# A change to a kernel

A Trainium2 kernel in Tile. Each change is traced through the code before it is run; then its result is given, and at the end why.

## The inputs

The reference program's inputs, by name, type and shape:

~~~text
x: float32 [8, 16, 256, 256]
L0_conv_weights: float32 [3, 3, 16, 8, 16]
L1_conv_base_weight: float32 [16, 16, 9, 9]
L1_conv_spline_weight: float32 [16, 16, 9, 9, 8]
L1_conv_spline_scaler: float32 [16, 16, 9, 9]
L1_conv_bias_weight: float32 [16]
L2_conv_Wq: float32 [256, 256]
L2_conv_bq: float32 [256]
L2_conv_Wk: float32 [256, 256]
L2_conv_bk: float32 [256]
L2_conv_Wv: float32 [256, 256]
L2_conv_bv: float32 [256]
L3_conv_weight: float32 [16, 16, 3, 3]
~~~

## The kernel

This version passes the check below. Parts that the changes do not touch are left out, as marked.

~~~python
from contextlib import ExitStack
import numpy as np
import concourse.bass as bass
import concourse.tile as tile
from concourse import mybir
from concourse._compat import with_exitstack
F32 = mybir.dt.float32
AF = mybir.ActivationFunctionType
ALU = mybir.AluOpType
AX = mybir.AxisListType
PSUM = bass.MemoryType.PSUM
DRAM = bass.MemoryType.DRAM
B, C, H, W = 8, 16, 256, 256
P = 128
# ... lines 15 to 31 stand in the diff
        "group": (lo[:, None] // 2 == lo[None, :] // 2) / 16.0,
        "same_lo": lo[:, None] == lo[None, :],
        "ones": np.ones((P, P)),
        "mean": np.full((P, P), 1.0 / P),
# ... lines 36 to 44 stand in the diff
    at = 0
    cols = []
    for name, a in parts.items():
        a = np.asarray(a, np.float32)
        _CONST[name] = (at, a.shape[1])
        at += a.shape[1]
        cols.append(a)
    return np.ascontiguousarray(np.concatenate(cols, 1))
def _ident3():
    a = np.zeros((R3 + 2, C, 3, C, R3), np.float32)
    for c in range(C):
        for r in range(R3):
            a[r + 1, c, 1, c, r] = 1.0
    return a.reshape(P, 3 * C * R3)
def _embedding():
    n = 256
    pos = np.arange(C * n, dtype=np.float32)[:, None]
    step = np.float32(-(np.log(10000.0) / n))
    div = np.exp(np.arange(0, n, 2, dtype=np.float32) * step).astype(np.float32)
    ang = (pos * div).astype(np.float32)
    emb = np.zeros((C * n, n), np.float32)
    emb[:, 0::2] = np.sin(ang)
    emb[:, 1::2] = np.cos(ang)
    emb = emb.reshape(C, 2, P, 2, 8, 16)
# ... lines 69 to 81 stand in the diff
    main = np.zeros((8, C, 9, 3, 8, C), np.float32)
    edge = np.zeros((8, C, 9, 3, 2, 2, C), np.float32)
    for ro in range(8):
        for dh in range(3):
            ri = ro + dh - 1
            if 0 <= ri < 8:
                main[ri, :, :, :, ro] = bt[:, :, dh]
    edge[7, :, :, :, 0, 0] = bt[:, :, 0]
    edge[0, :, :, :, 1, 1] = bt[:, :, 2]
    main = main.reshape(P, 9 * 3 * P)
    edge = edge.reshape(P, 9 * 3 * 64)
    b1 = np.tile(bias, 8).reshape(P, 1)
    qk = np.concatenate([wq.T, wk.T], 1).reshape(2, P, 512).transpose(1, 0, 2)
    v = wv.T.reshape(2, P, 256).transpose(1, 0, 2)
    bqk = np.broadcast_to(np.concatenate([bq, bk]), (P, 512))
    b2v = bv.reshape(2, P).T
    l3 = np.zeros((R3 + 2, C, 3, C, R3), np.float32)
    for dh in range(3):
        for dw in range(3):
            for ro in range(R3):
                l3[ro + dh, :, dw, :, ro] = w3[:, :, 2 - dh, 2 - dw].T
    l3 = l3.reshape(P, 3 * C * R3)
    made = dict(l0=l0, sw=sw, sc=sc, main=main, edge=edge, b1=b1, qk=qk, v=v, bqk=bqk, b2v=b2v, l3=l3)
    return {k: np.ascontiguousarray(a, np.float32) for k, a in made.items()}
class _Net:
    def __init__(self, ctx, tc, d, out):
        self.tc, self.nc, self.d, self.out = tc, tc.nc, d, out
        self.const = ctx.enter_context(tc.tile_pool(name="const", bufs=1))
        self.dram = ctx.enter_context(tc.tile_pool(name="scratch", bufs=1, space=DRAM))
        nc = self.nc
        nc.scalar.preload_act_table_set("natural_log_exp_and_others")
        n = d["consts"].shape[1]
# ... lines 114 to 119 stand in the diff
    def rstd(self, pool, var, name):
        nc = self.nc
        n = var.shape[1]
        v = pool.tile([P, n], F32, name=f"{name}_v")
        nc.vector.tensor_scalar(v, var, EPS, None, ALU.add)
        r = pool.tile([P, n], F32, name=f"{name}_r")
        nc.scalar.activation(r, v, AF.Ln)
        nc.scalar.activation(r, r, AF.Exp, scale=-0.5)
        t = pool.tile([P, n], F32, name=f"{name}_t")
        nc.vector.tensor_tensor(t, r, r, ALU.mult)
        nc.vector.tensor_tensor(t, t, v, ALU.mult)
        nc.vector.tensor_scalar(t, t, -0.5, 1.5, ALU.mult, ALU.add)
        nc.vector.tensor_tensor(r, r, t, ALU.mult)
        return r
    def combine(self, pool, psum, avg, mean, var, name):
        nc = self.nc
        n = mean.shape[1]
        ps = psum.tile([P, n], F32, name=f"{name}_pm", tag="gn")
        nc.tensor.matmul(ps, avg, mean, start=True, stop=True)
        m = pool.tile([P, n], F32, name=f"{name}_m")
        nc.vector.tensor_copy(m, ps)
        e = pool.tile([P, n], F32, name=f"{name}_e")
        nc.vector.tensor_tensor(e, mean, m, ALU.subtract)
        nc.vector.tensor_tensor(e, e, e, ALU.mult)
        nc.vector.tensor_tensor(e, e, var, ALU.add)
        ps2 = psum.tile([P, n], F32, name=f"{name}_pv", tag="gn")
        nc.tensor.matmul(ps2, avg, e, start=True, stop=True)
        return m, self.rstd(pool, ps2, name)
    def by_channel(self, pool, psum, m, r, name, sel="same_lo"):
        nc = self.nc
        dg = pool.tile([P, 2, 8], F32, name=f"{name}_dg_{sel}")
        nc.vector.tensor_scalar(dg[:, 0, :], self.k["hi8"], m, None, ALU.mult)
        nc.vector.tensor_scalar(dg[:, 1, :], self.k["hi8"], r, None, ALU.mult)
        ps = psum.tile([P, 2, 8], F32, name=f"{name}_pb_{sel}", tag="gn")
        nc.tensor.matmul(ps, self.k[sel], dg, start=True, stop=True)
        out = self.const.tile([P, 2, 8], F32, name=f"{name}_bc_{sel}")
        nc.vector.tensor_copy(out, ps)
        return out
    def stats_bc(self, st, name, sels=("same_lo",)):
        nc, tc = self.nc, self.tc
        with tc.tile_pool(name=f"{name}_sb", bufs=1) as pool, tc.tile_pool(
            name=f"{name}_ps", bufs=1, space=PSUM
        ) as psum:
            mv = pool.tile([P, 2], F32, name=f"{name}_mv")
            nc.vector.bn_aggr(mv, st.rearrange("p n s -> p (n s)"))
            m, r = self.combine(pool, psum, self.k["pair"], mv[:, 0:1], mv[:, 1:2], name)
            return [self.by_channel(pool, psum, m, r, name, sel) for sel in sels]
    def stats0(self):
        nc, tc = self.nc, self.tc
        x = self.d["x"].rearrange("b c h w -> (b c) (h w)")
        n, cols = 16, 4096
        with tc.tile_pool(name="s0", bufs=3) as pool, tc.tile_pool(name="s0s", bufs=1) as one:
            st = one.tile([P, n * 8, 6], F32, name="st0")
            for i in range(n):
                t = pool.tile([P, cols], F32, name="xs")
# ... lines 175 to 352 stand in the diff
            while todo or going:
                if todo and turn % APART == 0:
                    going.append(one_tile(todo.pop(0)))
                turn += 1
                going = [g for g in going if next(g, "end") != "end"]
            return stats
    def layer1(self, bc, bc8, images=range(B), strips=range(16)):
        nc, tc = self.nc, self.tc
        with ExitStack() as st:
            one = st.enter_context(tc.tile_pool(name="l1_one", bufs=1))
            tw = one.tile([P, 4, 3, 2, C], F32, name="tw")
            wm = one.tile([P, 3, 4, 2 * C], F32, name="wm")
            we = one.tile([P, 3, 2, 2 * C], F32, name="we")
            with tc.tile_pool(name="l1_w", bufs=1) as pool:
                sw = pool.tile([P, 9, 9 * C], F32, name="sw")
                nc.sync.dma_start(out=sw.rearrange("p m f -> p (m f)"), in_=self.d["sw"])
                sc = pool.tile([P, 9, 9 * C], F32, name="sc")
                nc.sync.dma_start(out=sc.rearrange("p m f -> p (m f)"), in_=self.d["sc"])
                main = pool.tile([P, 9, 3 * P], F32, name="main")
                nc.sync.dma_start(out=main.rearrange("p m f -> p (m f)"), in_=self.d["main"])
                edge = pool.tile([P, 9, 3 * 64], F32, name="edge")
                nc.sync.dma_start(out=edge.rearrange("p m f -> p (m f)"), in_=self.d["edge"])
                nc.vector.tensor_tensor(sw, sw, sc, ALU.mult)
                ws = pool.tile([P, 3, 3, C], F32, name="ws")
                wf = ws.rearrange("p h w o -> p (h w o)")
                nc.vector.tensor_reduce(wf, sw.rearrange("p m f -> p f m"), AX.X, ALU.add)
                nc.vector.tensor_scalar(wf, wf, 1.0 / 6.0, None, ALU.mult)
# ... lines 380 to 383 left out
                nc.vector.tensor_reduce(
                    wm.rearrange("p w q m -> p (w q m)"), main.rearrange("p m f -> p f m"), AX.X, ALU.add
                )
                nc.vector.tensor_reduce(
                    we.rearrange("p w q m -> p (w q m)"), edge.rearrange("p m f -> p f m"), AX.X, ALU.add
                )
            nc.scalar.preload_act_table_set("silu_and_others")
            io = st.enter_context(tc.tile_pool(name="l1_io", bufs=2))
            mid = st.enter_context(tc.tile_pool(name="l1_mid", bufs=2))
            psum = st.enter_context(tc.tile_pool(name="l1_ps", bufs=4, space=PSUM))
            b1 = one.tile([P, 1], F32, name="b1")
            nc.sync.dma_start(out=b1, in_=self.d["b1"])
            sd = one.tile([P, 8], F32, name="sd")
            nc.vector.tensor_scalar(sd, bc8[:, 1, :], 1.0 / GRID_H, None, ALU.mult)
            bd = one.tile([P, 8], F32, name="bd")
            nc.vector.tensor_tensor(bd, bc8[:, 0, :], sd, ALU.mult)
            bz = one.tile([P, 8], F32, name="bz")
            nc.vector.tensor_tensor(bz, bc[:, 0, :], bc[:, 1, :], ALU.mult)
            nc.vector.tensor_scalar(bz, bz, -1.0, None, ALU.mult)
            nc.vector.tensor_scalar(bd, bd, -1.0, self.k["centre"], ALU.mult, ALU.add)
            two = one.tile([P, 1], F32, name="two")
            nc.vector.memset(two, 2.0)
            def bases(pool, out, d):
                shape = list(d.shape)
                h = pool.tile(shape, F32, name="h")
                nc.scalar.activation(h, d, AF.Relu, bias=two, scale=-1.0)
                e = pool.tile(shape, F32, name="e")
                nc.vector.tensor_scalar(e, d, 1.0, 1.0, ALU.min, ALU.subtract)
                nc.scalar.activation(h, h, AF.Square)
                g = pool.tile(shape, F32, name="g")
                nc.scalar.activation(g, e, AF.Square, scale=2.0)
                nc.vector.scalar_tensor_tensor(h, d, 2.0, h, ALU.subtract, ALU.mult)
                nc.vector.tensor_tensor(g, g, e, ALU.mult)
                nc.vector.tensor_tensor(out, g, h, ALU.subtract)
            d0 = one.tile([P, 1], F32, name="d0")
            nc.scalar.activation(d0, self.k["centre"], AF.Abs)
            z0 = one.tile([P, 1], F32, name="z0")
            bases(one, z0, d0)
            zrow = one.tile([P, WP], F32, name="zrow")
            nc.vector.tensor_copy(zrow, z0.to_broadcast([P, WP]))
            ring = []
            for i in range(4):
                t = one.tile([P, 8, 2, WP], F32, name=f"bases{i}")
                for col in (0, WP - 1):
                    nc.vector.tensor_copy(
                        t[:, :, :, col : col + 1].rearrange("p r k o -> p (r k) o"),
                        z0.unsqueeze(1).to_broadcast([P, 16, 1]),
                    )
                ring.append(t)
            sring = []
            for i in range(4):
                s = one.tile([P, 2, WP], F32, name=f"silu{i}")
                nc.vector.memset(s, 0.0)
                sring.append(s)
            stats = self.const.tile([P, 8, 16, 6], F32, name="st2")
            def features(b, j):
                i = b * 16 + j
                t = ring[i % 4]
                x = self.x1[j, b]
                res = io.tile([P, 2, W], F32, name="res1", bufs=4)
                nc.sync.dma_start(
                    out=res.rearrange("p k w -> p (k w)"), in_=x.rearrange("c r k w -> r c (k w)")
                )
                for half in range(2):
                    rs = slice(half * 4, half * 4 + 4)
                    d = io.tile([P, 4, 2, W], F32, name="d", bufs=5)
                    nc.sync.dma_start(
                        out=d.rearrange("p r k w -> p (r k w)"),
                        in_=x[:, rs].rearrange("c r k w -> c (r k w)").unsqueeze(1).to_broadcast([C, 8, 8 * W]),
                    )
                    nc.scalar.activation(d, d, AF.Abs, bias=bd[:, b : b + 1], scale=sd[:, b : b + 1])
                    bases(mid, t[:, rs, :, 1 : 1 + W], d)
                nc.scalar.activation(
                    sring[i % 4][:, :, 1 : 1 + W], res, AF.Silu, bias=bz[:, b : b + 1], scale=bc[:, 1, b : b + 1]
                )
                return res
            def conv_strip(b, j, res):
                i = b * 16 + j
                cur = ring[i % 4]
                up = ring[(i - 1) % 4][:, 7, 1, :] if j else zrow
                down = ring[(i + 1) % 4][:, 0, 0, :] if j < 15 else zrow
                s, above, below = sring[i % 4], sring[(i - 1) % 4], sring[(i + 1) % 4]
                ps = psum.tile([P, 2, W], F32, name="ps")
                def mm(n, k, lhs, rhs, start=False, stop=False):
                    out = ps[32 * n : 32 * n + 32]
# ... lines 469 to 471 left out
                for q in (1, 2, 0, 3):
                    for dx in range(3):
                        lhs = tw[:, q, dx].rearrange("p r o -> p (r o)")
                        cols = slice(dx, dx + W)
                        for n in range(4):
# ... lines 477 to 483 left out
                            else:
                                mm(n, None, lhs, cur[:, r, :, cols], start=q == 1 and dx == 0)
                for dx in range(3):
                    cols = slice(dx, dx + W)
                    if j:
                        mm(0, 0, we[:, dx, 0], above[:, 1, cols])
                    mm(3, 0, we[:, dx, 1], s[:, 1, cols])
                    mm(0, 1, we[:, dx, 0], s[:, 0, cols])
                    if j < 15:
                        mm(3, 1, we[:, dx, 1], below[:, 0, cols])
                for dx in range(3):
                    for n in range(4):
                        mm(n, None, wm[:, dx, n], s[:, :, dx : dx + W], stop=dx == 2)
                y = io.tile([P, 16, 2, 16], F32, name="y1")
                for k in range(2):
                    nc.vector.scalar_tensor_tensor(
                        y[:, :, k, :],
                        ps[:, k].rearrange("p (n j) -> p n j", j=16),
                        b1,
                        res[:, k].rearrange("p (n j) -> p n j", j=16),
                        ALU.add,
                        ALU.add,
# ... lines 506 to 512 left out
            res = {todo[0]: features(*todo[0])}
# ... lines 514 to 518 left out
    def stats2(self, st):
        nc, tc = self.nc, self.tc
        with tc.tile_pool(name="g2_sb", bufs=1) as pool, tc.tile_pool(name="g2_ps", bufs=1, space=PSUM) as psum:
            mv = pool.tile([P, 2, 8], F32, name="g2_mv")
# ... lines 523 to 533 left out
            ps = psum.tile([P, 256], F32, name="g2_pb", tag="gn")
# ... lines 535 to 538 left out
    def layer2(self, bc, images=range(B), channels=range(C)):
        nc, tc = self.nc, self.tc
        with ExitStack() as st:
            one = st.enter_context(tc.tile_pool(name="l2_one", bufs=1))
            load = st.enter_context(tc.tile_pool(name="l2_load", bufs=2))
            mid = st.enter_context(tc.tile_pool(name="l2_mid", bufs=2))
            psum = st.enter_context(tc.tile_pool(name="l2_ps", bufs=2, space=PSUM))
            wqk = one.tile([P, 2, 512], F32, name="wqk")
            nc.sync.dma_start(out=wqk, in_=self.d["qk"])
            wv = one.tile([P, 2, 256], F32, name="wv2")
# ... lines 549 to 553 left out
            emb = one.tile([P, 2, C, 256], F32, name="emb")
            nc.sync.dma_start(out=emb, in_=self.d["emb"])
            stats = self.const.tile([P, P, 6], F32, name="st3")
            for b in images:
                x2 = self.x2[b]
                pt = load.tile([P, 2, 8, C, 32], F32, name="pt")
                for hn in range(16):
                    at = hn % 8 * 16
                    nc.sync.dma_start(
                        out=pt[at : at + 16, hn // 8].rearrange("n r c f -> n (r c) f"),
                        in_=x2[hn].rearrange("r c n k j -> n (r c) (k j)"),
                    )
                for c in channels:
                    if c % 8 == 0:
                        res = load.tile([P, 8, 16, 2, 16], F32, name="res2")
                        nc.sync.dma_start(
                            out=res.rearrange("p c n k j -> p (c n k j)"),
                            in_=x2[:, :, c : c + 8].rearrange("h r c n k j -> (h r) (c n k j)"),
                        )
                    self.attend(mid, psum, b, c, pt, res, emb, wqk, wv, bqk, bv, bc, stats)
                nc.sync.dma_start(out=self.x3[b][0:1], in_=self.x3[b][H : H + 1])
                nc.sync.dma_start(out=self.x3[b][H + 1 : H + 4], in_=self.x3[b][1:4])
            return stats
    def attend(self, mid, psum, b, c, pt, res, emb, wqk, wv, bqk, bv, bc, stats):
        nc = self.nc
        t = mid.tile([P, 2, 8, 32], F32, name="t")
        nc.vector.tensor_scalar(
            t, pt[:, :, :, c, :], bc[:, 0, b, c : c + 1], bc[:, 1, b, c : c + 1], ALU.subtract, ALU.mult
        )
        t = t.rearrange("p h r f -> p h (r f)")
        nc.gpsimd.tensor_tensor(t, t, emb[:, :, c, :], ALU.add)
        qk = mid.tile([P, 2, 512], F32, name="qk")
        for k in range(2):
            ps = psum.tile([P, 512], F32, name="pqk")
            for n in range(2):
                nc.tensor.matmul(ps, t[:, n, k * P : (k + 1) * P], wqk[:, n, :], start=n == 0, stop=n == 1)
            nc.vector.tensor_tensor(qk[:, k, :], ps, bqk, ALU.add)
        pv = psum.tile([P, 2, 256], F32, name="pv")
        vt = mid.tile([P, 2, 2, 2, 8, 8], F32, name="vt")
        for k in range(2):
            for n in range(2):
                nc.tensor.matmul(pv[:, k], wv[:, n, k * P : (k + 1) * P], t[:, n, :], start=n == 0, stop=n == 1)
        for k in range(2):
            src = pv[:, k].rearrange("p (r i o s) -> p o i r s", r=8, i=2, o=2)
            for o in range(2):
                nc.scalar.activation(vt[:, k, o], src[:, o], AF.Identity, bias=bv[:, k : k + 1])
        ps = psum.tile([P, 2, 256], F32, name="psc")
        for k in range(2):
            for n in range(2):
                nc.tensor.matmul(
                    ps[:, k],
# ... lines 605 to 610 left out
        nc.scalar.activation(a, ps, AF.Sigmoid, scale=1.0 / 16.0)
# ... lines 612 to 617 left out
        y = mid.tile([P, 2, 16, 16], F32, name="y2", bufs=3)
        nc.vector.tensor_tensor(
            y,
            po.rearrange("p o (n j) -> p o n j", j=16),
            res[:, c % 8].rearrange("p n k j -> p k n j"),
            ALU.add,
        )
        y = y.rearrange("p o n j -> p o (n j)")
        i = b * C + c
        nc.vector.bn_stats(stats[:, i, :], y.rearrange("p o w -> p (o w)"))
        rows = self.x3[b][1 : 1 + H, c].rearrange("(h k r) w -> k h r w", k=2, r=8)
        for k in range(2):
            nc.sync.dma_start(out=rows[k], in_=y[:, k])
    def stats3(self, st):
        nc, tc = self.nc, self.tc
        with tc.tile_pool(name="g3_sb", bufs=1) as pool, tc.tile_pool(name="g3_ps", bufs=1, space=PSUM) as psum:
            mv = pool.tile([P, 2, P], F32, name="g3_mv")
            for i in range(P):
                nc.vector.bn_aggr(mv[:, :, i], st[:, i])
            pm = psum.tile([P, P], F32, name="g3_pm0", tag="gn")
            nc.tensor.matmul(pm, self.k["mean"], mv[:, 0], start=True, stop=True)
            e = pool.tile([P, P], F32, name="g3_e0")
            nc.vector.tensor_tensor(e, mv[:, 0], pm, ALU.subtract)
            nc.vector.tensor_tensor(e, e, e, ALU.mult)
            nc.vector.tensor_tensor(e, e, mv[:, 1], ALU.add)
            own = pool.tile([P, 2], F32, name="g3_own")
            for i, a in enumerate((mv[:, 0], e)):
                pc = psum.tile([P, 1], F32, name="g3_pc", tag="gn")
                nc.tensor.matmul(pc, a, self.k["mean"][:, 0:1], start=True, stop=True)
                nc.vector.tensor_copy(own[:, i : i + 1], pc)
            m, r = self.combine(pool, psum, self.k["pair"], own[:, 0:1], own[:, 1:2], "g3")
            return self.by_channel(pool, psum, m, r, "g3")
    def layer3(self, bc, images=range(B)):
        nc, tc = self.nc, self.tc
        m3, groups, G = C * R3, -(-H // R3), 16
        with ExitStack() as st:
            one = st.enter_context(tc.tile_pool(name="l3_one", bufs=1))
            io = st.enter_context(tc.tile_pool(name="l3_io", bufs=4))
            psum = st.enter_context(tc.tile_pool(name="l3_ps", bufs=6, space=PSUM))
            w = one.tile([P, 3, m3], F32, name="w3")
            nc.sync.dma_start(out=w.rearrange("p t m -> p (t m)"), in_=self.d["l3"])
            nm = one.tile([P, 8], F32, name="nm3")
            nc.vector.tensor_tensor(nm, bc[:, 0, :], bc[:, 1, :], ALU.mult)
            nc.vector.tensor_scalar(nm, nm, -1.0, None, ALU.mult)
            bias = one.tile([m3, 8], F32, name="bias3")
            pb = psum.tile([m3, 8], F32, name="p3b", tag="p3b", bufs=1)
            for dw in range(3):
                nc.tensor.matmul(pb, w[:, dw, :], nm, start=dw == 0, stop=dw == 2)
            nc.vector.tensor_copy(bias, pb)
            for b in images:
                ws = io.tile([P, 3, m3], F32, name="ws3", bufs=2)
                nc.vector.scalar_tensor_tensor(
                    ws.rearrange("p t m -> p (t m)"),
                    w.rearrange("p t m -> p (t m)"),
                    bc[:, 1, b : b + 1],
                    self.k["ident3"],
                    ALU.mult,
                    ALU.add,
                )
                for g0 in range(0, groups, G):
                    n = min(G, groups - g0)
                    xs = io.tile([P, G, WP], F32, name="x3s")
                    at = self.x3[b][g0 * R3, 0]
                    nc.sync.dma_start(
                        out=xs[:, :n, 1 : 1 + W],
                        in_=bass.AP(tensor=at.tensor, offset=at.offset, ap=[[W, P], [R3 * C * W, n], [1, W]]),
                    )
                    nc.vector.tensor_copy(xs[:, :n, 0:1], xs[:, :n, W : W + 1])
                    nc.vector.tensor_copy(xs[:, :n, WP - 1 : WP], xs[:, :n, 1:2])
                    y = io.tile([m3, G, W], F32, name="y3")
                    for g in range(0, n, 2):
                        e = min(2, n - g)
                        ps = psum.tile([m3, 2, W], F32, name="p3s")
                        for dw in range(3):
                            nc.tensor.matmul(
                                ps[:, :e],
                                ws[:, dw, :],
                                xs[:, g : g + e, dw : dw + W],
                                start=dw == 0,
                                stop=dw == 2,
                            )
                        nc.scalar.activation(y[:, g : g + e], ps[:, :e], AF.Identity, bias=bias[:, b : b + 1])
                    yo = y.rearrange("(o r) g w -> r o g w", r=R3)
                    for r in range(R3):
                        k = min(n, -(-(H - r) // R3) - g0)
                        at = self.out[b, 0, g0 * R3 + r]
                        nc.scalar.dma_start(
                            out=bass.AP(tensor=at.tensor, offset=at.offset, ap=[[H * W, C], [R3 * W, k], [1, W]]),
                            in_=yo[r, :, :k],
                        )
# ... lines 708 to 714 stand in the diff
def _arrays(
    x,
    L0_conv_weights,
    L1_conv_base_weight,
    L1_conv_spline_weight,
    L1_conv_spline_scaler,
    L1_conv_bias_weight,
    L2_conv_Wq,
    L2_conv_bq,
    L2_conv_Wk,
    L2_conv_bk,
    L2_conv_Wv,
    L2_conv_bv,
    L3_conv_weight,
):
    made = _layout(
        *map(
            np.asarray,
            (
# ... lines 734 to 748 left out
    return {"x": np.ascontiguousarray(x), "consts": _consts(), "emb": _embedding(), **made}
def kernel(**inputs):
    import concourse.bacc as bacc
    from concourse.bass_utils import run_bass_kernel_spmd
# ... lines 753 to 757 left out
    out = nc.dram_tensor("out_0_dram", (B, C, H, W), F32, kind="ExternalOutput").ap()
# ... lines 759 to 762 left out
~~~

## The check

Each version is built for the chip and then run in the instruction-level simulator with its race detector on. The run must end, and the outputs must be finite and agree with the reference within bounds. A version can fail by a data race, a semaphore race, a deadlock, NaN or inf, wrong values, a read of memory that it has not written, or a refusal by the build. The simulator fills memory that was never written with NaN and refuses most reads of bytes that still belong to an earlier tile. Tile gives a tile its slot at its first write; tiles of one tag take their slots in the order in which the code first writes them, while other ready work may be reordered; a deadlock over slots is found when the kernel is built. The race detector takes semaphore waits and drains, with what follows from them, as order. Queue order serves between TensorE's matmuls and transposes, except in the row-tile case below; on another engine it does not order a compute instruction's write after an earlier compute instruction's read, whatever the distance. It also counts as data races, when nothing orders them, two engines on one PSUM bank and 32-partition quadrant, reads included; two matmuls from different row tiles of one tiling mode into one bank and quadrant; and two Pool instructions in which different Q7 cores both read or both write the same 16 partitions, the cores being counted from each operand's start partition. A wait on an engine's compute instruction covers its earlier compute instructions. Most reads of SBUF or PSUM bytes last written under another tensor's name are refused, padding included.

## Change 1, to the kernel above

~~~diff
--- before.py
+++ after.py
@@ -15,17 +15,29 @@
 WP = W + 2
 GRID_H = 0.4
 EPS = 1e-5
-APART = 5
+TILES = H // 4
+APART = 6
 R3 = 6
 _CONST = {}
 def _consts():
     p = np.arange(P)
     hi, lo = p // 16, p % 16
-    q = np.arange(64)
-    sel = np.stack([a * 8 + hi[:, None] == q[None, :] for a in range(8)], 1)
-    fold = np.stack([k * 16 + lo[:, None] == q[None, :] for k in range(4)], 1)
-    unfold = np.zeros((P, 4, P), np.float32)
-    unfold[:64] = fold.transpose(2, 1, 0)
+    fold = np.stack([h * 16 + lo[:, None] == np.arange(32)[None, :] for h in range(2)], 1)
+    unfold = np.zeros((4, 2, C, 2, 4, P), np.float32)
+    for h in range(2):
+        for k in range(4):
+            unfold[k, h, :, h, k] = np.arange(C)[:, None] == lo[None, :]
+    sel = np.stack([a * 8 + hi[:, None] == np.arange(32)[None, :] for a in range(4)], 1)
+    spread = np.zeros((2, B, 8, B - 1, 8, C), np.float32)
+    for a in range(B - 1):
+        for b in range(8):
+            spread[:, a, b, a, b] = 1.0
+    diff = np.zeros((B, C, C, B), np.float32)
+    for i in range(C):
+        for a in range(B - 1):
+            diff[a, i, i, a] = 1.0
+            diff[B - 1, i, i, a] = -1.0
+        diff[:, i, i, B - 1] = 1.0 / B
     parts = {
         "ident": np.eye(P),
         "pair": 0.5 * (p[:, None] // 2 == p[None, :] // 2),
@@ -36,9 +48,11 @@
         "same_c8": lo[:, None] == p[None, :] // 8,
         "hi8": hi[:, None] == np.arange(8)[None, :],
         "row0": p[:, None] == np.arange(16)[None, :],
-        "fold": fold.reshape(P, 4 * 64),
-        "unfold": unfold.reshape(P, 4 * P),
-        "sel": sel.reshape(P, 8 * 64),
+        "fold": fold.reshape(P, 2 * 32),
+        "unfold": unfold.reshape(P, 8 * P),
+        "sel": sel.reshape(P, 4 * 32),
+        "diff": diff.reshape(P, P),
+        "spread": spread.reshape(P, 7 * P),
         "centre": -(p[:, None] % 8 - 3.5),
         "ident3": _ident3(),
     }
@@ -69,13 +83,13 @@
     return np.ascontiguousarray(emb.transpose(2, 1, 0, 4, 3, 5)).reshape(P, 2, C, n)
 def _layout(w0, bw, sw, sc, bias, wq, bq, wk, bk, wv, bv, w3):
     w0 = w0.reshape(3, 3, C, P)
-    l0 = np.zeros((4, 2, C, 2, 2, P), np.float32)
+    l0 = np.zeros((2, 2, 4, C, 2, P), np.float32)
     for j in range(2):
         for kh in range(3):
-            l0[j + kh, 0, :, j, 0] = w0[kh, 0]
-            l0[j + kh, 1, :, j, 0] = w0[kh, 1]
-            l0[j + kh, 0, :, j, 1] = w0[kh, 2]
-    l0 = l0.reshape(P, 4 * P)
+            for dx in range(2):
+                l0[0, dx, j + kh, :, j] = w0[kh, dx]
+                l0[1, dx, j + kh, :, j] = w0[kh, 2]
+    l0 = l0.reshape(2, P, 2 * P).transpose(1, 0, 2)
     sw = sw.transpose(1, 4, 2, 3, 0).reshape(P, 81 * C)
     sc = np.broadcast_to(sc.transpose(1, 2, 3, 0).reshape(C, 1, 81 * C), (C, 8, 81 * C)).reshape(P, 81 * C)
     bt = bw.transpose(1, 2, 3, 0).reshape(C, 9, 3, 3, C)
@@ -114,6 +128,7 @@
         ct = self.const.tile([P, n], F32, name="ct")
         nc.sync.dma_start(out=ct, in_=d["consts"])
         self.k = {name: ct[:, at : at + w] for name, (at, w) in _CONST.items()}
+        self.d0 = self.dram.tile([(H + 2) * P * WP + 16], F32, name="d0")
         self.x1 = self.dram.tile([16, B, C, 8, 2, W], F32, name="x1")
         self.x2 = [self.dram.tile([16, 8, C, 16, 2, 16], F32, name=f"x2_{b}") for b in range(B)]
         self.x3 = [self.dram.tile([H + 4, C, W], F32, name=f"x3_{b}") for b in range(B)]
@@ -175,178 +190,210 @@
                 nc.sync.dma_start(out=t, in_=x[:, i * cols : (i + 1) * cols])
                 for j in range(8):
                     nc.vector.bn_stats(st[:, i * 8 + j, :], t[:, j * 512 : (j + 1) * 512])
-            return self.stats_bc(st, "g0")[0]
-    def squash(self, pool, psum, s, name):
-        nc = self.nc
-        sq = pool.tile([P, 512], F32, name="sq", tag="q_sq")
-        nc.scalar.activation(sq, s, AF.Square)
-        n2 = psum.tile([64, P], F32, name="n2", tag="n2", bufs=2)
-        fold = self.k["fold"].rearrange("p (k m) -> p k m", k=4)
-        for k in range(4):
-            nc.tensor.matmul(n2, fold[:, k, :], sq[:, k * P : (k + 1) * P], start=k == 0, stop=k == 3)
-        m = pool.tile([64, P], F32, name="m", tag="q_m")
-        nc.vector.tensor_scalar(m, n2, 1e-18, None, ALU.max)
-        f = pool.tile([64, P], F32, name="f", tag="q_f")
-        nc.scalar.activation(f, m, AF.Ln)
-        nc.scalar.activation(f, f, AF.Exp, scale=0.5)
-        r = pool.tile([64, P], F32, name="r", tag="q_r")
-        nc.vector.reciprocal(r, f)
-        nc.vector.tensor_tensor(r, r, m, ALU.mult)
-        nc.vector.tensor_tensor(f, f, r, ALU.add)
-        nc.vector.tensor_scalar(m, m, 2.0, 2.0, ALU.mult, ALU.add)
-        nc.vector.reciprocal(m, m)
-        nc.vector.tensor_tensor(f, f, m, ALU.mult)
-        fb = psum.tile([P, 512], F32, name="fb", tag="n2", bufs=2)
-        unfold = self.k["unfold"].rearrange("p (k m) -> p k m", k=4)
-        for k in range(4):
-            nc.tensor.matmul(fb[:, k * P : (k + 1) * P], unfold[:64, k, :], f, start=True, stop=True)
-        p = pool.tile([P, 512], F32, name=name, tag=f"q_{name}")
-        nc.vector.tensor_tensor(p, s, fb, ALU.mult)
-        return p
-    def route(self, pools, v, p, name):
-        nc = self.nc
-        big, small, psum = pools
-        bc = p.unsqueeze(1).to_broadcast([P, 8, 512])
-        pr = big.tile([P, 8, 512], F32, name="pr", tag="big")
-        nc.vector.tensor_tensor(pr, v, bc, ALU.mult)
-        pl = psum.tile([64, 512], F32, name="pl", tag="cv", bufs=3)
-        sel = self.k["sel"].rearrange("p (a m) -> p a m", a=8)
-        for a in range(8):
-            nc.tensor.matmul(pl, sel[:, a, :], pr[:, a, :], start=a == 0, stop=a == 7)
-        ls = small.tile([64, 512], F32, name="ls")
-        nc.scalar.copy(ls, pl)
-        yield
-        lg = psum.tile([P, 4, 8, 8], F32, name="lg", tag="lg", bufs=2)
-        for k in range(4):
-            nc.tensor.transpose(
-                lg[:, k].rearrange("p a b -> p (a b)"), ls[:, k * P : (k + 1) * P], self.k["ident"][:64, :64]
-            )
-        mx = small.tile([P, 4, 8], F32, name="mx")
-        nc.vector.tensor_reduce(mx, lg.rearrange("p k a b -> p k b a"), AX.X, ALU.max)
-        e = small.tile([P, 4, 8, 8], F32, name="e")
-        nc.vector.tensor_tensor(e, lg, mx.unsqueeze(2).to_broadcast([P, 4, 8, 8]), ALU.subtract)
-        nc.scalar.activation(e, e, AF.Exp)
-        sm = small.tile([P, 4, 8], F32, name="sm")
-        nc.vector.tensor_reduce(sm, e.rearrange("p k a b -> p k b a"), AX.X, ALU.add)
-        nc.vector.reciprocal(sm, sm)
-        nc.vector.tensor_tensor(e, e, sm.unsqueeze(2).to_broadcast([P, 4, 8, 8]), ALU.mult)
-        rt = psum.tile([64, 512], F32, name="rt", tag="rt", bufs=1)
-        for k in range(4):
-            nc.tensor.transpose(
-                rt[:, k * P : (k + 1) * P], e[:, k].rearrange("p a b -> p (a b)"), self.k["ident"]
-            )
-        rs = small.tile([64, 512], F32, name="rs")
-        nc.scalar.copy(rs, rt)
-        rd = self.dram.tile([8, 8, 512], F32, name="rd", bufs=3)
-        nc.sync.dma_start(out=rd.rearrange("a b x -> (a b) x"), in_=rs)
-        wv = big.tile([P, 8, 512], F32, name="wv", tag="big")
-        for b in range(B):
-            nc.sync.dma_start(
-                out=wv[b * 16 : b * 16 + 16], in_=rd[:, b, :].unsqueeze(0).to_broadcast([16, 8, 512])
-            )
-        yield
-        nc.vector.tensor_tensor(wv, wv, v, ALU.mult)
-        nc.vector.tensor_tensor(wv[:, 0:4], wv[:, 0:4], wv[:, 4:8], ALU.add)
-        nc.vector.tensor_tensor(wv[:, 0:2], wv[:, 0:2], wv[:, 2:4], ALU.add)
-        s = small.tile([P, 512], F32, name=name)
-        nc.vector.tensor_tensor(s, wv[:, 0], wv[:, 1], ALU.add)
-        yield
-        return s
-    def layer0(self, bc, tiles=range(128)):
+            with tc.tile_pool(name="g0_ps", bufs=1, space=PSUM) as psum:
+                mv = one.tile([P, 2], F32, name="g0_mv")
+                nc.vector.bn_aggr(mv, st.rearrange("p n s -> p (n s)"))
+                m, r = self.combine(one, psum, self.k["pair"], mv[:, 0:1], mv[:, 1:2], "g0")
+                wd = self.const.tile([P, P], F32, name="wd")
+                nc.vector.tensor_scalar(wd, self.k["diff"], r, None, ALU.mult)
+                pb = psum.tile([P, 1], F32, name="g0_pb", tag="gn")
+                nc.tensor.matmul(pb, wd, m, start=True, stop=True)
+                bd = self.const.tile([P, 1], F32, name="bd0")
+                nc.vector.tensor_scalar(bd, pb, -1.0, None, ALU.mult)
+                return wd, bd
+    def layer0(self, wd, bd, tiles=range(TILES)):
         nc, tc = self.nc, self.tc
-        x = self.d["x"]
-        xf = x.rearrange("b c h w -> (b c) (h w)")
+        xf = self.d["x"].rearrange("b c h w -> (b c) (h w)")
+        last = B - 1
         with ExitStack() as st:
             one = st.enter_context(tc.tile_pool(name="l0_one", bufs=1))
             io = st.enter_context(tc.tile_pool(name="l0_io", bufs=2))
-            big = st.enter_context(tc.tile_pool(name="l0_big", bufs=3))
+            big = st.enter_context(tc.tile_pool(name="l0_big", bufs=2))
             small = st.enter_context(tc.tile_pool(name="l0_small", bufs=2))
             psum = st.enter_context(tc.tile_pool(name="l0_ps", bufs=1, space=PSUM))
             w = one.tile([P, 2, 2, P], F32, name="w0")
-            nc.sync.dma_start(out=w.rearrange("p j k m -> p (j k m)"), in_=self.d["l0"])
-            stats = self.const.tile([P, 128, 6], F32, name="st1")
-            mean = bc[:, 0, :].unsqueeze(2)
-            rstd = bc[:, 1, :].unsqueeze(2)
+            nc.sync.dma_start(out=w.rearrange("p s j m -> p (s j m)"), in_=self.d["l0"].rearrange("p s f -> p (s f)"))
+            tiny = one.tile([P, 1], F32, name="tiny")
+            nc.vector.memset(tiny, 1e-18)
+            stats = self.const.tile([P, 2 * TILES, 6], F32, name="st1")
+            ident = self.k["ident"]
+            fold = self.k["fold"].rearrange("p (h m) -> p h m", h=2)
+            unfold = self.k["unfold"].rearrange("p (h k m) -> p h k m", h=2, k=4)
+            sel = self.k["sel"].rearrange("p (a m) -> p a m", a=4)
+            spread = self.k["spread"].rearrange("p (a m) -> p a m", a=last)
+            ROW = P * WP
             ring = []
-            for i in range(3):
-                t = one.tile([P, 8, WP], F32, name=f"raw{i}")
-                nc.vector.tensor_copy(t, mean.to_broadcast([P, 8, WP]))
+            for i in range(2):
+                t = one.tile([P, 4, WP], F32, name=f"dn{i}")
+                nc.vector.memset(t, 0.0)
                 ring.append(t)
+            for row in (0, H + 1):
+                nc.sync.dma_start(
+                    out=self.d0[row * ROW : row * ROW + ROW].rearrange("(p w) -> p w", p=P), in_=ring[0][:, 0, :]
+                )
+            def prepare(i):
+                xs = io.tile([P, 2, 512], F32, name="xs", bufs=2)
+                nc.sync.dma_start(out=xs.rearrange("p h x -> p (h x)"), in_=xf[:, i * 1024 : i * 1024 + 1024])
+                t = ring[i % 2]
+                for h in range(2):
+                    ps = psum.tile([P, 2, W], F32, name="pd", tag="cv", bufs=2)
+                    nc.tensor.matmul(ps.rearrange("p r w -> p (r w)"), wd, xs[:, h], start=True, stop=True)
+                    nc.scalar.activation(t[:, 2 * h : 2 * h + 2, 1 : 1 + W], ps, AF.Identity, bias=bd)
+                at = (1 + 4 * i) * ROW
+                nc.scalar.dma_start(
+                    out=self.d0[at : at + 4 * ROW].rearrange("(r p w) -> p r w", r=4, p=P), in_=t
+                )
             def load(i):
-                h = 2 * i
-                raw = ring[i % 3]
-                for r in range(4):
-                    row = h - 1 + r
-                    if not 0 <= row < H:
-                        at = slice(r * 32, r * 32 + 32)
-                        nc.vector.tensor_copy(raw[at], mean[at].to_broadcast([32, 8, WP]))
-                        continue
+                out = []
+                for h in range(2):
+                    t = io.tile([P, 8 * WP], F32, name="kt", bufs=2)
                     for dx in range(2):
-                        at = r * 32 + dx * 16
+                        at = (4 * i + 2 * h) * ROW + dx
                         nc.sync.dma_start(
-                            out=raw[at : at + 16, :, 1 - dx : 1 - dx + W],
-                            in_=x[:, :, row, :].rearrange("a c w -> c a w"),
+                            out=t[dx * 64 : dx * 64 + 64],
+                            in_=self.d0[at : at + 4 * ROW].rearrange("(p f) -> p f", f=8 * WP),
                         )
-                res = io.tile([P, 512], F32, name="res", bufs=4)
-                nc.sync.dma_start(out=res, in_=xf[:, h * W : h * W + 512])
-                xn = io.tile([P, 8, WP], F32, name="xn")
-                nc.gpsimd.tensor_tensor(xn, raw, mean.to_broadcast([P, 8, WP]), ALU.subtract)
-                nc.gpsimd.tensor_tensor(xn, xn, rstd.to_broadcast([P, 8, WP]), ALU.mult)
-                x4 = io.tile([P, 4, WP], F32, name="x4")
-                nc.gpsimd.tensor_tensor(x4, xn[:, 0:4], xn[:, 4:8], ALU.add)
-                nc.gpsimd.tensor_tensor(x4[:, 0:2], x4[:, 0:2], x4[:, 2:4], ALU.add)
-                nc.gpsimd.tensor_tensor(x4[:, 0], x4[:, 0], x4[:, 1], ALU.add)
-                return xn, x4, res
+                    out.append(t.rearrange("p (a w) -> p a w", a=8))
+                res = io.tile([P, 2, 512], F32, name="res", bufs=2)
+                nc.sync.dma_start(out=res.rearrange("p h x -> p (h x)"), in_=xf[:, i * 1024 : i * 1024 + 1024])
+                return out, res
+            def votes(t, v, h, j):
+                for g in range(2):
+                    ps = [psum.tile([P, 2, W], F32, name="cv", bufs=2) for _ in range(2)]
+                    for n in range(2):
+                        a = 4 * g + 2 * n
+                        nc.tensor.matmul(ps[n], w[:, 0, j, :], t[:, a : a + 2, 0:W], start=True, stop=False)
+                    for n in range(2):
+                        a = 4 * g + 2 * n
+                        at = slice(n * 64, n * 64 + 64)
+                        nc.tensor.matmul(
+                            ps[n], w[at, 1, j, :], t[at, a : a + 2, 2 - n : 2 - n + W], start=False, stop=True
+                        )
+                    for n in range(2):
+                        a = 4 * g + 2 * n
+                        nc.scalar.copy(v[:, a : a + 2, h, j * W : j * W + W], ps[n])
+            def squash(s):
+                n2 = psum.tile([P, P], F32, name="n2", tag="fb")
+                for h in range(2):
+                    sq = small.tile([P, 512], F32, name="sq")
+                    nc.scalar.activation(sq, s[:, h], AF.Square)
+                    for k in range(4):
+                        nc.tensor.matmul(
+                            n2[32 * k : 32 * k + 32],
+                            fold[:, h, :],
+                            sq[:, k * P : k * P + P],
+                            start=h == 0,
+                            stop=h == 1,
+                        )
+                t = small.tile([P, P], F32, name="t")
+                nc.scalar.activation(t, n2, AF.Ln, bias=tiny)
+                nc.scalar.activation(t, t, AF.Exp, scale=0.5)
+                u = small.tile([P, P], F32, name="u")
+                nc.scalar.activation(u, t, AF.Square)
+                den = small.tile([P, P], F32, name="den")
+                nc.vector.scalar_tensor_tensor(den, n2, 1.0, t, ALU.add, ALU.mult)
+                nc.vector.tensor_tensor(u, u, n2, ALU.add)
+                nc.vector.reciprocal(den, den)
+                f = small.tile([P, P], F32, name="f")
+                nc.vector.scalar_tensor_tensor(f, u, 0.5, den, ALU.mult, ALU.mult)
+                return f
+            def factor(f, h):
+                fb = psum.tile([P, 512], F32, name="fb")
+                for k in range(4):
+                    nc.tensor.matmul(fb[:, k * P : k * P + P], unfold[:, h, k, :], f, start=True, stop=True)
+                return fb
+            def logits(v, s, f, p1, first):
+                pl = psum.tile([P, 512], F32, name="pl", tag="m")
+                for h in range(2):
+                    p = factor(f, h)
+                    nc.vector.tensor_tensor(p, s[:, h], p, ALU.mult)
+                    if first:
+                        nc.scalar.copy(p1[:, h], p)
+                    else:
+                        nc.vector.tensor_tensor(p, p, p1[:, h], ALU.add)
+                    for a0, n in ((0, 4), (4, 3)):
+                        pr = big.tile([P, 4, 512], F32, name="pr")
+                        nc.vector.tensor_tensor(
+                            pr[:, :n], v[:, a0 : a0 + n, h], p.unsqueeze(1).to_broadcast([P, n, 512]), ALU.mult
+                        )
+                        at = 64 * h + 8 * a0
+                        for a in range(n):
+                            nc.tensor.matmul(
+                                pl[at : at + 32], sel[:, a, :], pr[:, a, :], start=a == 0, stop=a == n - 1
+                            )
+                ls = small.tile([P, 512], F32, name="ls")
+                nc.scalar.copy(ls, pl)
+                return ls
+            def softmax(ls):
+                lg = psum.tile([P, 8, 8, 8], F32, name="lg", tag="m")
+                for k in range(4):
+                    nc.tensor.transpose(
+                        lg[:, 2 * k : 2 * k + 2].rearrange("p k a b -> p (k a b)"), ls[:, k * P : k * P + P], ident
+                    )
+                mx = small.tile([P, 8, 8], F32, name="mx")
+                nc.vector.tensor_reduce(mx, lg.rearrange("p k a b -> p k b a"), AX.X, ALU.max)
+                e = small.tile([P, 8, 8, 8], F32, name="e")
+                nc.vector.tensor_tensor(e, lg, mx.unsqueeze(2).to_broadcast([P, 8, 8, 8]), ALU.subtract)
+                nc.scalar.activation(e, e, AF.Exp)
+                sm = small.tile([P, 8, 8], F32, name="sm")
+                nc.vector.tensor_reduce(sm, e.rearrange("p k a b -> p k b a"), AX.X, ALU.add)
+                nc.vector.reciprocal(sm, sm)
+                nc.vector.tensor_tensor(e, e, sm.unsqueeze(2).to_broadcast([P, 8, 8, 8]), ALU.mult)
+                rt = psum.tile([P, 512], F32, name="rt", tag="m")
+                for k in range(4):
+                    nc.tensor.transpose(
+                        rt[:, k * P : k * P + P], e[:, 2 * k : 2 * k + 2].rearrange("p k a b -> p (k a b)"), ident
+                    )
+                rs = small.tile([P, 512], F32, name="rs")
+                nc.scalar.copy(rs, rt)
+                return rs
+            def weighted(v, rs):
+                s = small.tile([P, 2, 512], F32, name="s", bufs=3)
+                for a in range(last):
+                    rb = psum.tile([P, 2, 512], F32, name="rb", bufs=2)
+                    for h in range(2):
+                        at = slice(64 * h, 64 * h + 64)
+                        nc.tensor.matmul(rb[:, h], spread[at, a, :], rs[at], start=True, stop=True)
+                    dd = small.tile([P, 2, 512], F32, name="dd", bufs=3)
+                    nc.vector.scalar_tensor_tensor(dd, rb, 1.0 / B, v[:, a], ALU.subtract, ALU.mult)
+                    nc.gpsimd.tensor_tensor(s, s if a else v[:, last], dd, ALU.add)
+                return s
             tiles = list(tiles)
-            loaded = {tiles[0]: load(tiles[0])}
             def one_tile(i):
-                h = 2 * i
-                if i + 1 in tiles:
-                    loaded[i + 1] = load(i + 1)
-                xn, x4, res = loaded.pop(i)
-                v = big.tile([P, 8, 512], F32, name="v", bufs=2)
-                for j in range(2):
-                    for a in range(0, 8, 2):
-                        cv = psum.tile([P, 2, W], F32, name="cv", tag="cv", bufs=3)
-                        for k in range(2):
-                            nc.tensor.matmul(
-                                cv,
-                                w[:, j, k, :],
-                                xn[:, a : a + 2, 2 * k : 2 * k + W],
-                                start=k == 0,
-                                stop=k == 1,
-                            )
-                        nc.scalar.copy(v[:, a : a + 2, j * W : (j + 1) * W], cv)
+                if i + 2 < TILES:
+                    prepare(i + 2)
+                kt, res = load(i)
+                yield
+                v = big.tile([P, 8, 2, 512], F32, name="v")
+                for h in range(2):
+                    for j in range(2):
+                        votes(kt[h], v, h, j)
+                        yield
+                s = v[:, last]
+                f = squash(s)
+                p1 = small.tile([P, 2, 512], F32, name="p1", bufs=1)
+                yield
+                for it in range(2):
+                    ls = logits(v, s, f, p1, it == 0)
                     yield
-                ms = psum.tile([P, 2, W], F32, name="ms", tag="n2", bufs=2)
-                for j in range(2):
-                    for k in range(2):
-                        nc.tensor.matmul(
-                            ms[:, j],
-                            w[:, j, k, :],
-                            x4[:, 0, 2 * k : 2 * k + W],
-                            start=k == 0,
-                            stop=k == 1,
-                        )
-                s1 = small.tile([P, 512], F32, name="s1")
-                nc.scalar.activation(s1, ms.rearrange("p j w -> p (j w)"), AF.Copy, scale=0.125)
-                pools = (big, small, psum)
-                p1 = self.squash(small, psum, s1, "p1")
-                yield
-                s2 = yield from self.route(pools, v, p1, "s2")
-                p2 = self.squash(small, psum, s2, "p2")
-                nc.vector.tensor_tensor(p2, p2, p1, ALU.add)
-                yield
-                s3 = yield from self.route(pools, v, p2, "s3")
-                p3 = self.squash(small, psum, s3, "p3")
-                y = io.tile([P, 512], F32, name="y")
-                nc.vector.tensor_tensor(y, p3, res, ALU.add)
-                nc.vector.bn_stats(stats[:, i, :], y)
-                r = h % 8
+                    rs = softmax(ls)
+                    yield
+                    s = weighted(v, rs)
+                    yield
+                    f = squash(s)
+                    yield
+                for h in range(2):
+                    fb = factor(f, h)
+                    nc.vector.tensor_tensor(s[:, h], s[:, h], fb, ALU.mult)
+                    nc.gpsimd.tensor_tensor(s[:, h], s[:, h], res[:, h], ALU.add)
+                    nc.vector.bn_stats(stats[:, 2 * i + h, :], s[:, h])
+                r = 4 * i % 8
                 nc.sync.dma_start(
-                    out=self.x1[h // 16, :, :, r : r + 2, h // 8 % 2, :].rearrange("b c r w -> (b c) r w"),
-                    in_=y.rearrange("p (r w) -> p r w", r=2),
-                )
+                    out=self.x1[i // 4, :, :, r : r + 4, i // 2 % 2, :].rearrange("b c r w -> (b c) r w"),
+                    in_=s.rearrange("p h (r w) -> p (h r) w", w=W),
+                )
+            for i in range(min(2, TILES)):
+                prepare(i)
             going = []
             todo = list(tiles)
             turn = 0
@@ -708,7 +755,7 @@
 @with_exitstack
 def net_kernel(ctx: ExitStack, tc: tile.TileContext, d: dict, out: bass.AP):
     net = _Net(ctx, tc, d, out)
-    st = net.layer0(net.stats0())
+    st = net.layer0(*net.stats0())
     st = net.layer1(*net.stats_bc(st, "g1", ("same_lo", "same_c8")))
     st = net.layer2(net.stats2(st))
     net.layer3(net.stats3(st))
~~~

### Trace

1. The hunks in order.
 - Constants: `APART` 5 to 6, `TILES` = 64; new `fold`, `unfold`, `sel`, `diff`, `spread` columns of `ct`.
 - `_layout`: `l0` becomes [128, 2, 256].
 - `_Net.__init__`: DRAM scratch `d0`, flat, `(H + 2) * P * WP + 16` floats.
 - `stats0`: now returns `wd` and `bd0`, with PSUM tag `gn`.
 - `layer0`: four image rows per tile; rings `dn0` and `dn1`; tags `xs`, `kt`, `res`, `v`, `pr`, `s`, `dd`, `p1`; PSUM tags `cv`, `fb`, `m`, `rb`.
 - `net_kernel`: unpacks two results.

2. PSUM space. `cv` (with `pd`) is 2 KiB × 2, so 2 banks. `fb` (with `n2`) takes 1. `m` (`pl`, `lg`, `rt`, each 512 floats) takes 1. `rb` is [P, 2, 512], two banks × 2, so 4. The total is 8 of 8. The `stats0` pool closes before `layer0`. It fits.

3. SBUF. `v` 65536 and `pr` 16384 give 81920 B. `io` is 8192 + 16512 + 8192 = 32896. `small` is about 50176. `one` is about 10.4 KB. `const` is about 26 KB, of which `ct` is 3449 columns, 13796 B. The sum is near 201 KB against about 213 KB usable, a margin above 5 KiB.

4. The algebra of `diff`. Partition (a,c) feeds column c*8+a. For a<7 the result is x_a − x_7 times rstd, and column 7 is the mean over a. `bd` is −(wd.T m), so interior cells get the normalised values. The zero edges of `dn` match the old padding, which was the mean before subtraction. The votes are linear, so `v[:, 7]` is the mean vote and also the first s. Σ r_a v_a = mean + Σ_{a<7}(r_a − 1/8)d_a, which `weighted` computes with its subtract of `1.0 / B`. Logits relative to a = 7 leave the softmax unchanged. Rows 56..63 of each half come from `sel` columns 24..31, which are zero for n = 3. Values agree.

5. Convolution indices. A `d0` row holds (c, a, w), so four rows give 64 partitions (r, c) of 8*258 floats. Half dx = 0 read at 0 is kw 0; half dx = 1 read at 0 is kw 1. For kw 2, n = 0 reads from 2 and n = 1 reads from 1 of the shifted half. `l0[1, dx]` holds `w0[kh, 2]` in both halves. This closes.

6. Squash and spread. `fold` puts the norm of (k,h,c) at partition 32k+16h+c and `unfold` reads it there. 0.5(t²+n2)/((n2+1)t) is the old Newton-corrected form. `tiny` keeps Ln finite. `spread` maps row 64h+8a+b to partitions (b,c). These are right.

7. Row tiles. `spread[at, a, :]` uses rows 0..63 into `rb[:, 0]` and 64..127 into `rb[:, 1]`, which are different banks. In `votes` the K=64 matmuls go to `ps[0]` and `ps[1]`, again different banks. The K=128 matmul before them is another tiling mode, so the one-mode rule is not met. Reuse of either slot passes through a ScalarE copy or VectorE read. `n2[32 * k : 32 * k + 32]` and `pl[at : at + 32]` start in separate quadrants, and the Trainium skill's PSUM page clears `has_written` per bank and quadrant, so the starts do not hurt each other.

8. Operands. `tensor_tensor(p, s[:, h], p)` has one PSUM input and an fp32 PSUM output, which is legal. GpSimd touches only `s`, `v`, `dd` and `res`, all in SBUF. `scalar_tensor_tensor(den, n2, 1.0, t, ...)` has one PSUM input.

9. Slots. Each tile has 15 segments and a new one begins every 6 turns. `v(i+2)` is written at turn 13 and `v(i)` is last read in `weighted` at turn 12. `p1(i+1)` is written at turn 12 and `p1(i)` is last read at turn 10. `kt(i+1)` is loaded at turn 6 and `kt(i)` is read until turn 4. `s` with 3 slots: writes at 8, 12, 14, 18; the one of turn 8 is done by 10.

10. Can `res` with `bufs=2` deadlock? `res(i+2)` is loaded at turn 12 while `res(i)` is read at turn 14, so that load must wait for code that comes later. Between them come tile i's squash and `factor`, which use `fb`, and segments 1 and 2 of tile i+2, which use `kt` and not `res`. Tile i+1's work does not need `res(i+2)` either. On the sync queue nothing that tile i's last segments need stands behind the waiting load. There is no cycle, only a delay.

11. Writers of `d0`. Rows 0 and 257 are written from `ring[0][:, 0, :]`. `prepare(i)` writes rows 1+4i to 4+4i, so i = 0..63 covers 1..256. `load(i)` needs rows 4i to 4i+5; `prepare(i+1)`, traced earlier, reaches 4i+8. The middle trip i = 31 reads rows 124..129, all written.

12. The shifted half. `at = (4 * i + 2 * h) * ROW + dx`, then `self.d0[at : at + 4 * ROW]`. For i = 63, h = 1, dx = 1: start 254*ROW + 1, end 258*ROW + 1. The last float is index 258*ROW. The tile is 258*ROW + 16 long, so this is in bounds. Who wrote index 258*ROW? The zero-row write for row 257 ends at 258*ROW exclusive, and `prepare(63)` ends at 257*ROW. Nothing else writes `d0`, so the 16-float tail is never written.

13. Is that float used? It lands in `kt` partition 127, a = 7, w = 257. The matmuls read w 0..255 and, in the dx = 1 half, 1..256. It never reaches a result, so no output would be NaN. The DMA itself still reads one unwritten word, filled with NaN, on every schedule, and the check names a read of memory not written as a failure. Other shifted loads cross only into written rows.

14. Store to `x1`: rows 4i.. map to strip i//4, k = i//2%2, r = 4i%8, matching the layout. `st1` keeps 128 entries.

15. Weighing. Space, slots, banks and values hold; the `res` wait is a delay. The one certain finding is the dx = 1 load of the last tile, which reads the unwritten tail of `d0`. Its NaN is harmless to the result, so a pass remains possible if the simulator does not test a DMA source word by word. The forecast is a refused read of never-written memory.

Verdict before the run: it reads memory that it has not written, or goes out of bounds (chance of passing: 42 in 100).

### Result

The version produced NaN or inf.

~~~text
NonfiniteError: d0_63 has 1 nan elements, 0.0007570251937984497%
~~~

## Trying a fix

Steps 12 and 13 found this. The `dx = 1` load for `i = 63`, `h = 1` reads `4 * ROW` = 132096 floats; one NaN in 132096 is the message's 0.000757 %. That float is index `258 * ROW`, first of the unwritten 16-float tail of `d0`.

~~~diff
--- before.py
+++ after.py
@@ -232,4 +232,8 @@
                     out=self.d0[row * ROW : row * ROW + ROW].rearrange("(p w) -> p w", p=P), in_=ring[0][:, 0, :]
                 )
+            end = (H + 2) * ROW
+            nc.sync.dma_start(
+                out=self.d0[end : end + 16].rearrange("(p w) -> p w", p=1), in_=ring[0][0:1, 0, 0:16]
+            )
             def prepare(i):
                 xs = io.tile([P, 2, 512], F32, name="xs", bufs=2)
~~~

The new DMA copies 16 zeros from `ring[0]`, after its memset and before `prepare(0)` refills it, over exactly the tail of `d0`. The last shifted load then reads only written floats, and Tile orders it after this write. No tile or slot is added, and no used value changes. What remains is a second fault hidden by the stop in the last load, such as a race reported only when the run ends. Chance of passing: 86 in 100.

The patched version passed the check.

The patched version passed, so the single unwritten float was the only fault that the check saw; it was not run on a chip. The patch cures the read at its source by writing zeros to the whole tail. It gives up no part of the change and costs one small DMA, which the fill of `dn0` by `prepare(0)` must wait for. Shortening the last shifted load would have been another place to mend.

## Why change 1 failed

The deciding rule, that never-written memory holds NaN and that a NaN which a float DMA reads fails even where no result uses it, comes from the check and the message. Before the change there was no `d0`: each shifted row came straight from `x`, and the border columns of `raw` had been filled with the mean.

By the code, a chip would not be harmed, since the matmuls never read that float in `kt`. The added write makes the read defined and changes no result; no chip run shows this.

The trace in hindsight. Steps 12 and 13 decided it, and both hold when recounted. Step 4 is wrong as worded where it gives x_a − x_7 times one rstd: `wd` scales each partition by its own `r`, so the column holds r_a x_a − r_7 x_7 before the bias. Its conclusion that the values agree is untouched. Step 10 has one slip that does not touch its conclusion: at turn 14 `going` runs tile i before tile i+2, so only segment 1 of tile i+2, and not segment 2, comes between the load of `res(i+2)` and the last read of `res(i)`.

The result settles step 15's doubt: the simulator does object to a single NaN in a DMA source, though it reports a NaN and not the refused read that step 15 forecast. The patched version keeps `res` with `bufs=2`, so step 10's delay without a cycle holds in the build and simulator. Step 3's `const` total rests partly on left-out lines; the patched version shows that the pools fit.

To carry over. When a flat scratch buffer is padded so that a shifted view stays in bounds, compare the last index of the last shifted read with the last index written, and not only with the buffer's size. Here one unused word was enough to fail the check.
